# A change to a kernel

A Trainium2 kernel in Tile for eight cores. Each change is traced through the code before it is run; then its result is given, and at the end why.

## The inputs

From the reference program:

~~~python
kernel_name = 'mk_seq_postln_d1_jaxref_r8_dfd1be'
_drawn_inputs = setup_float32
def setup_float32(seed: int=0):
    np.random.seed(seed)
    _w = jnp.asarray
    def _L0_attn_setup():
        import jax, jax.numpy as jnp
        import numpy as np
        EPS = 1e-06
        def _rmsnorm(x, w):
            ms = jnp.mean(jnp.square(x), axis=-1, keepdims=True)
            return x * jax.lax.rsqrt(ms + EPS) * w
        key = jax.random.key(0)
        k1, k2, k3 = jax.random.split(key, 3)
        B, T, D = (4, 512, 128)
        d_inner = D
        x = jax.random.normal(k1, (B, T, D), dtype=jnp.float32)
        w_norm = jnp.ones((D,), dtype=jnp.float32)
        W_in = jax.random.normal(k2, (D, 3 * d_inner), dtype=jnp.float32) / np.sqrt(D)
        lambda_log = jnp.full((d_inner,), -0.5, dtype=jnp.float32)
        W_out = jax.random.normal(k3, (d_inner, D), dtype=jnp.float32) / np.sqrt(d_inner)
        return {'x': x, 'w_norm': w_norm, 'W_in': W_in, 'lambda_log': lambda_log, 'W_out': W_out}
    _L0_attn_in = _L0_attn_setup()
    def _L0_ffn_setup():
        import jax, jax.numpy as jnp
        import numpy as np
        HIDDEN = 128
        INTER = 256
        NUM_EXPERTS = 8
        TOPK = 2
        STD = 0.02
        key = jax.random.key(0)
        k1, k2, k3, k4 = jax.random.split(key, 4)
        return {'hidden_states': jax.random.normal(k1, (1, 256, HIDDEN), dtype=jnp.float32), 'w1': jax.random.normal(k2, (NUM_EXPERTS, 2 * INTER, HIDDEN), dtype=jnp.float32) * STD, 'w2': jax.random.normal(k3, (NUM_EXPERTS, HIDDEN, INTER), dtype=jnp.float32) * STD, 'router_w': jax.random.normal(k4, (NUM_EXPERTS, HIDDEN), dtype=jnp.float32) * STD}
    _L0_ffn_in = _L0_ffn_setup()
    _d = {'L0_attn_x': _L0_attn_in['x'], 'L0_attn_w_norm': _L0_attn_in['w_norm'], 'L0_attn_W_in': _L0_attn_in['W_in'], 'L0_attn_lambda_log': _L0_attn_in['lambda_log'], 'L0_attn_W_out': _L0_attn_in['W_out'], 'L0_ffn_w1': _L0_ffn_in['w1'], 'L0_ffn_w2': _L0_ffn_in['w2'], 'L0_ffn_router_w': _L0_ffn_in['router_w']}
    _x0 = _d['L0_attn_x']
    _d['L0_attn_x'] = jax.random.normal(jax.random.fold_in(jax.random.key(0), 1), (8, 1024, 128), dtype=_x0.dtype)
    del _x0
    return _d
def setup_float32(seed=0):
    import zlib
    import numpy as np
    out = dict(_drawn_inputs(seed))
    spreads = {'L0_attn_w_norm': (1.0, 0.6), 'L0_attn_lambda_log': (-0.5, 0.6)}
    factors = {'L0_ffn_w1': 8.0, 'L0_ffn_w2': 8.0, 'L0_ffn_router_w': 8.0}
    for name, (base, spread) in spreads.items():
        noise = np.random.default_rng([zlib.crc32(name.encode()), seed]).standard_normal(out[name].shape)
        drawn = base * np.exp(spread * noise) if base else spread * noise
        out[name] = jnp.asarray(drawn.astype(out[name].dtype))
    for name, factor in factors.items():
        out[name] = (out[name] * factor).astype(out[name].dtype)
    return out
def setup_inputs():
    return {k: jnp.asarray(v).astype(jnp.bfloat16) for k, v in setup_float32(0).items()}
~~~

## The kernel

This version passes the check below.

~~~python
import ml_dtypes
import numpy as np
import concourse.bass as bass
import concourse.tile as tile
from concourse import mybir
from concourse.libnrt import PhysicalAddress, get_dma_mask_from_physical, logical_to_physical_core_id
BF = mybir.dt.bfloat16
F32 = mybir.dt.float32
AF = mybir.ActivationFunctionType
OP = mybir.AluOpType
AX = mybir.AxisListType
ET = mybir.EngineType
NCH = 4
TC = 256
J = 2
P = 128
def input_shard_spec():
    return {"L0_attn_x": (("core_a", "core_b", "hbm"), None, None)}
def _route(arm, rank):
    node = getattr(arm.pa, "node_id", 0)
    tgt = int(logical_to_physical_core_id(arm.logical - rank, node))
    pa = PhysicalAddress.from_phys(tgt, node)
    return pa.pnc, pa.rid, get_dma_mask_from_physical(arm.pa.phys, tgt)
def _arrivals(arm):
    node = getattr(arm.pa, "node_id", 0)
    n = 0
    for r in range(1, 8):
        src = int(logical_to_physical_core_id(arm.logical + r, node))
        n += get_dma_mask_from_physical(src, arm.pa.phys).bit_count()
    return n
def kernel(tc, ins, outs):
    nc = tc.nc
    V, S, G, T = nc.vector, nc.scalar, nc.gpsimd, nc.tensor
    out = outs[0]
    x = ins["L0_attn_x"][0]
    PSUM = bass.MemoryType.PSUM
    cnp = np.zeros((P, P + J * 136), dtype=np.float32)
    cnp[:, :P] = np.eye(P)
    cnp[0, P:] = np.tile(np.concatenate([np.zeros(P), np.arange(8) * -4e-6]), J)
    cst_d = nc.inline_tensor(cnp.astype(ml_dtypes.bfloat16), name="cst_c")
    with (
        tc.tile_pool(name="const", bufs=1) as cst,
        tc.tile_pool(name="keep", bufs=NCH) as kp,
        tc.tile_pool(name="work", bufs=3) as wk,
        tc.tile_pool(name="sm", bufs=4) as sm,
        tc.tile_pool(name="dr", bufs=NCH, space=bass.MemoryType.DRAM) as dr,
        tc.tile_pool(name="psg", bufs=2, space=PSUM) as psg,
        tc.tile_pool(name="psy", bufs=2, space=PSUM) as psy,
        tc.tile_pool(name="pso", bufs=2, space=PSUM) as pso,
        tc.tile_pool(name="psm", bufs=2, space=PSUM) as psm,
    ):
        S.preload_act_table(AF.Gelu)
        xt = cst.tile([P, NCH, J, P], BF, name="xt")
        xv = x.rearrange("(c p j) d -> p c j d", c=NCH, p=P)
        cc_ = cst.tile([P, P + J * 136], BF, name="cc_")
        win = cst.tile([P, 384], BF, name="win")
        wn = cst.tile([P, 1], BF, name="wn")
        ll = cst.tile([P, 1], BF, name="ll")
        wout = cst.tile([P, P], BF, name="wout")
        rw = cst.tile([8, P], BF, name="rw")
        nc.sync.dma_start(xt[:, 0], xv[:, 0])
        nc.scalar.dma_start(cc_[:], cst_d[:, :])
        nc.sync.dma_start(wn[:], ins["L0_attn_w_norm"].rearrange("(p o) -> p o", o=1))
        nc.scalar.dma_start(win[:], ins["L0_attn_W_in"][:, :])
        nc.sync.dma_start(xt[:, 1:], xv[:, 1:])
        nc.scalar.dma_start(wout[:], ins["L0_attn_W_out"][:, :])
        nc.sync.dma_start(ll[:], ins["L0_attn_lambda_log"].rearrange("(p o) -> p o", o=1))
        nc.scalar.dma_start(rw[:], ins["L0_ffn_router_w"][:, :])
        w1n = cst.tile([P, 8, 4, P], BF, name="w1n")
        w2n = cst.tile([P, 8, 256], BF, name="w2n")
        w1v = ins["L0_ffn_w1"].rearrange("e (p b) d -> p e b d", p=P)
        w2v = ins["L0_ffn_w2"].rearrange("e h i -> h e i")
        for q in range(4):
            nc.sync.dma_start(w1n[:, 2 * q : 2 * q + 2], w1v[:, 2 * q : 2 * q + 2])
            if q % 2 == 0:
                nc.sync.dma_start(w2n[:, 2 * q : 2 * q + 4], w2v[:, 2 * q : 2 * q + 4])
        eye = cc_[:, :P]
        mhalf = cst.tile([P, J], F32, name="mhalf")
        G.memset(mhalf[:], -0.5)
        ones = cst.tile([1, P], BF, name="ones")
        G.memset(ones[:], 1.0)
        wins = cst.tile([P, 384], BF, name="wins")
        RX = cst.tile([P, 136], BF, name="RX")
        RXl = cst.tile([P, 8], BF, name="RXl")
        RH = cst.tile([P, 136], BF, name="RH")
        RHl = cst.tile([P, 8], BF, name="RHl")
        def setup_in():
            wnf = cst.tile([P, 1], F32, name="wnf")
            V.tensor_scalar(wnf[:], wn[:], float(np.sqrt(P)), None, OP.mult)
            V.tensor_scalar(wins[:], win[:], wnf[:], None, OP.mult)
        def setup_out():
            lt = cst.tile([P, 1], F32, name="lt")
            S.activation(lt[:], ll[:], AF.Tanh, scale=0.5)
            lq = cst.tile([P, 1], F32, name="lq")
            V.tensor_scalar(lq[:], lt[:], -0.125, -0.125, OP.mult, OP.add)
            V.tensor_scalar(RH[:, :P], wout[:], lq[:], None, OP.mult)
            V.tensor_scalar(RX[:, :P], eye, 2.0, None, OP.mult)
            rs = cst.tile([8, 1], F32, name="rws")
            V.tensor_reduce(rs[:], rw[:], axis=AX.X, op=OP.add)
            rm = cst.tile([8, 1], F32, name="rwm")
            V.tensor_scalar(rm[:], rs[:], 1.0 / P, None, OP.mult)
            rc = cst.tile([8, P], F32, name="rwc")
            V.tensor_scalar(rc[:], rw[:], rm[:], None, OP.subtract)
            hl = cst.tile([8, 2, P], BF, name="rwhl")
            V.tensor_copy(hl[:, 0], rc[:])
            V.tensor_tensor(hl[:, 1], rc[:], hl[:, 0], OP.subtract)
            pt = psm.tile([P, 16 + P], BF, name="rwp", tag="m")
            for i in range(2):
                T.transpose(pt[:, i * 8 : i * 8 + 8], hl[:, i], cc_[:8, :8])
            T.transpose(pt[:, 16:], RH[:, :P], eye)
            rT = cst.tile([P, 16 + P], BF, name="rT")
            V.tensor_copy(rT[:], pt[:])
            V.tensor_scalar(RX[:, P:], rT[:, 0:8], 2.0, None, OP.mult)
            V.tensor_scalar(RXl[:], rT[:, 8:16], 2.0, None, OP.mult)
            pw = psm.tile([P, 8], F32, name="pw", tag="m")
            T.matmul(pw[:], rT[:, 16:], rT[:, 0:8], start=True, stop=False)
            T.matmul(pw[:], rT[:, 16:], rT[:, 8:16], start=False, stop=True)
            V.tensor_copy(RH[:, P:], pw[:])
            V.tensor_tensor(RHl[:], pw[:], RH[:, P:], OP.subtract)
        WT = cst.tile([P, 8, 768], BF, name="WT")
        def weights(e):
            pw = psm.tile([P, 768], BF, name="pw", tag="m")
            for b in range(4):
                T.transpose(pw[:, b * P : (b + 1) * P], w1n[:, e, b], eye)
            for h in range(2):
                T.transpose(pw[:, 512 + h * P : 512 + (h + 1) * P], w2n[:, e, h * P : (h + 1) * P], eye)
            o1 = WT[:, e, 0:512].rearrange("d (p b) -> d p b", b=4)
            i1 = pw[:, 0:512].rearrange("d (b p) -> d p b", b=4)
            if e % 2 == 0:
                S.copy(o1, i1)
                V.tensor_copy(WT[:, e, 512:], pw[:, 512:])
            else:
                V.tensor_copy(o1, i1)
                S.copy(WT[:, e, 512:], pw[:, 512:])
        def w1T(e, gy, h):
            o = gy * 256 + h * P
            return WT[:, e, o : o + P]
        def w2T(e, h):
            return WT[:, e, 512 + h * P : 512 + (h + 1) * P]
        def inv_sqrt(dst, src, add):
            t = sm.tile([P, J], F32, name="isq")
            V.tensor_scalar(t[:], src, add, None, OP.add)
            G.tensor_tensor(dst, t[:], mhalf[:], OP.pow)
        recv = [cst.tile([P, 7, TC], BF, name=f"recv{c}") for c in range(NCH)]
        with tc.collective(
            replica_groups=[list(range(8))], shared_outs=[r[:] for r in recv], sems=NCH
        ) as cc:
            st = [dict() for _ in range(NCH)]
            def A1(c):
                ss = kp.tile([P, J], F32, name="ss")
                sq = wk.tile([P, J, P], BF, name="sq")
                S.activation(sq[:, 0], xt[:, c, 0], AF.Square, accum_out=ss[:, 0:1])
                V.scalar_tensor_tensor(sq[:, 1], xt[:, c, 1], 1.0, xt[:, c, 1], OP.mult, OP.mult, accum_out=ss[:, 1:2])
                rstd = kp.tile([P, J], F32, name="rstd")
                inv_sqrt(rstd[:], ss[:], P * 1e-6)
                st[c]["rstd"] = rstd
            def A2(c):
                rstd = st[c]["rstd"]
                xn = wk.tile([P, J, P], BF, name="xn")
                pt = psm.tile([P, 2, TC], BF, name="pt", tag="m")
                for j in range(J):
                    V.tensor_scalar(xn[:, j], xt[:, c, j], rstd[:, j : j + 1], None, OP.mult)
                    T.transpose(pt[:, 0, j * P : (j + 1) * P], xn[:, j], eye)
                for j in range(J):
                    T.transpose(pt[:, 1, j * P : (j + 1) * P], xt[:, c, j], eye)
                xnT = wk.tile([P, TC], BF, name="xnT")
                V.tensor_copy(xnT[:], pt[:, 0])
                rhs = xnT[:].rearrange("d (j p) -> d p j", j=J)
                pg = psg.tile([P, 2, TC], F32, name="pgA", tag="g")
                pv = psy.tile([P, TC], F32, name="pvA", tag="y")
                for k in range(3):
                    o = pv[:] if k == 2 else pg[:, k]
                    T.matmul(o.rearrange("e (p j) -> e p j", j=J), wins[:, k * P : (k + 1) * P], rhs,
                             start=k != 1, stop=k != 0)
                tg = wk.tile([P, 2, TC], F32, name="tg")
                S.activation(tg[:], pg[:], AF.Tanh, scale=0.5)
                gv = wk.tile([P, TC], F32, name="gv")
                S.activation(gv[:], pv[:], AF.Gelu)
                xT = kp.tile([P, TC], BF, name="xT")
                S.copy(xT[:], pt[:, 1])
                st[c].update(tg=tg, gv=gv, xT=xT)
            def A3(c):
                tg, gv = st[c]["tg"], st[c]["gv"]
                aa = kp.tile([P, TC], F32, name="aa")
                G.tensor_scalar(aa[:], tg[:, 0], 0.5, 0.5, OP.mult, OP.add)
                m1 = wk.tile([P, TC], F32, name="m1")
                V.scalar_tensor_tensor(m1[:], tg[:, 1], 1.0, gv[:], OP.add, OP.mult)
                un = kp.tile([P, TC], F32, name="un")
                V.scalar_tensor_tensor(un[:], tg[:, 0], -1.0, m1[:], OP.add, OP.mult)
                st[c].update(aa=aa, un=un)
            def B1(c):
                h = kp.tile([P, TC], BF, name="h")
                V.tensor_tensor_scan(h[:], st[c]["aa"][:], st[c]["un"][:],
                                     0.0 if c == 0 else st[c - 1]["h"][:, TC - 1 : TC], OP.mult, OP.add)
                st[c]["h"] = h
                pz = psm.tile([P, J, 136], F32, name="pz", tag="m")
                T.matmul(pz[:].rearrange("p j n -> p (j n)"), ones[:], cc_[0:1, P:], start=True, stop=False)
                hv = h[:].rearrange("e (p j) -> e j p", j=J)
                xT = st[c]["xT"]
                for j in range(J):
                    xl = xT[:, j * P : (j + 1) * P]
                    T.matmul(pz[:, j], xl, RX[:], start=False, stop=False)
                    T.matmul(pz[:, j, P:], xl, RXl[:], start=False, stop=False)
                for j in range(J):
                    T.matmul(pz[:, j], hv[:, j], RH[:], start=False, stop=False)
                    T.matmul(pz[:, j, P:], hv[:, j], RHl[:], start=False, stop=j == J - 1)
                st[c]["pz"] = pz
            def B2(c):
                pz = st[c]["pz"]
                bs = sm.tile([P, J, 6], F32, name="bs")
                mv = kp.tile([P, J, 2], F32, name="mv")
                for j in range(J):
                    V.bn_stats(bs[:, j], pz[:, j, :P])
                    V.bn_aggr(mv[:, j], bs[:, j])
                r1 = kp.tile([P, J], F32, name="r1")
                inv_sqrt(r1[:], mv[:, :, 1], 1e-5)
                st[c].update(mv=mv, r1=r1)
            def B3(c):
                pz, mv, r1 = st[c]["pz"], st[c]["mv"], st[c]["r1"]
                x1 = wk.tile([P, J, P], BF, name="x1")
                px = psm.tile([P, TC], BF, name="px", tag="m")
                for j in range(J):
                    V.tensor_scalar(x1[:, j], pz[:, j, :P], mv[:, j, 0:1], r1[:, j : j + 1], OP.subtract, OP.mult)
                    T.transpose(px[:, j * P : (j + 1) * P], x1[:, j], eye)
                l = kp.tile([P, J, 8], F32, name="l")
                V.tensor_tensor(l[:], pz[:, :, P:], r1[:].unsqueeze(2).broadcast_to([P, J, 8]), OP.mult)
                x1T = kp.tile([P, TC], BF, name="x1T")
                V.tensor_copy(x1T[:], px[:])
                st[c].update(x1T=x1T, l=l)
            def B4(c):
                l = st[c]["l"]
                bc = lambda t: t.broadcast_to([P, J, 8])
                m8 = sm.tile([P, J, 8], F32, name="m8")
                for j in range(J):
                    V.max(m8[:, j], l[:, j])
                z = sm.tile([P, J, 8], F32, name="z")
                V.tensor_tensor(z[:], l[:], bc(m8[:, :, 0:1]), OP.subtract)
                th = sm.tile([P, J, 8], F32, name="th")
                S.activation(th[:], z[:], AF.Tanh, scale=0.5)
                sel = kp.tile([P, J, 8], F32, name="sel")
                V.tensor_tensor(sel[:], l[:], bc(m8[:, :, 1:2]), OP.is_ge)
                st[c].update(th=th, sel=sel)
            def B5(c):
                th, sel = st[c]["th"], st[c]["sel"]
                den = sm.tile([P, J, 8], F32, name="den")
                V.tensor_scalar(den[:], th[:], -1.0, 1.0, OP.mult, OP.add)
                rden = sm.tile([P, J, 8], F32, name="rden")
                V.reciprocal(rden[:], den[:])
                ex = sm.tile([P, J, 8], F32, name="ex")
                V.scalar_tensor_tensor(ex[:], th[:], 1.0, rden[:], OP.add, OP.mult)
                sme = sm.tile([P, J], F32, name="sme")
                V.tensor_reduce(sme[:], ex[:], axis=AX.X, op=OP.add)
                rs = sm.tile([P, J], F32, name="rs")
                V.reciprocal(rs[:], sme[:])
                sx = sm.tile([P, J, 8], F32, name="sx")
                V.tensor_tensor(sx[:], sel[:], ex[:], OP.mult)
                cw = kp.tile([P, 8, J], BF, name="cw")
                V.tensor_tensor(cw[:].rearrange("p e j -> p j e"), sx[:], rs[:].unsqueeze(2).broadcast_to([P, J, 8]), OP.mult)
                st[c]["cw"] = cw
            def B6(c):
                cw = st[c]["cw"]
                pc = psm.tile([8 * J, P], BF, name="pc", tag="m")
                T.transpose(pc[:], cw[:].rearrange("p e j -> p (e j)"), eye)
                ct = sm.tile([8 * J, P], BF, name="ct")
                S.copy(ct[:], pc[:])
                cd = dr.tile([8 * J, P], BF, name="cd")
                nc.sync.dma_start(cd[:], ct[:])
                cbc = kp.tile([P, 8, TC], BF, name="cbc")
                nc.sync.dma_start(cbc[:].rearrange("p e t -> p (e t)"),
                                  cd[:].rearrange("a b -> (a b)").partition_broadcast(P))
                st[c]["cbc"] = cbc
            units = [(c, e) for c in range(NCH) for e in range(8)]
            us = [dict() for _ in units]
            def U_xs(i):
                c, e = units[i]
                x1T = st[c]["x1T"]
                xs = wk.tile([P, TC], BF, name="xs")
                if c == 0:
                    cb = psm.tile([P, TC], F32, name="cb", tag="m")
                    for j in range(J):
                        T.matmul(cb[:, j * P : (j + 1) * P], st[c]["cw"][:, e, j : j + 1].broadcast_to([P, P]), eye,
                                 start=j == 0, stop=j == J - 1)
                    V.tensor_tensor(xs[:], x1T[:], cb[:], OP.mult)
                elif e % 2:
                    G.tensor_tensor(xs[:], x1T[:], st[c]["cbc"][:, e], OP.mult)
                else:
                    V.tensor_tensor(xs[:], x1T[:], st[c]["cbc"][:, e], OP.mult)
                us[i]["xs"] = xs
            def U_g(i):
                c, e = units[i]
                pg = psg.tile([P, 2, TC], F32, name="pg", tag="g")
                for h in range(2):
                    T.matmul(pg[:, h], w1T(e, 0, h), st[c]["x1T"][:], start=h == 0, stop=h == 1)
                sg = wk.tile([P, 2, TC], BF, name="sg")
                S.activation(sg[:], pg[:], AF.Silu)
                us[i]["sg"] = sg
            def U_y(i):
                c, e = units[i]
                py = psy.tile([P, 2, TC], F32, name="py", tag="y")
                for h in range(2):
                    T.matmul(py[:, h], w1T(e, 1, h), us[i]["xs"][:], start=h == 0, stop=h == 1)
                us[i]["py"] = py
            def U_gg(i):
                gg = wk.tile([P, 2, TC], BF, name="gg")
                V.tensor_tensor(gg[:], us[i]["py"][:], us[i]["sg"][:], OP.mult)
                us[i]["gg"] = gg
            def U_o(i):
                c, e = units[i]
                gg = us[i]["gg"]
                if e == 0:
                    po = pso.tile([P, J, P], F32, name="po", tag="o")
                    st[c]["po"] = po
                    for j in range(J):
                        T.matmul(po[:, j], st[c]["x1T"][:, j * P : (j + 1) * P], eye, start=j == 0, stop=False)
                po = st[c]["po"]
                for j in range(J):
                    for h in range(2):
                        T.matmul(po[:, j], gg[:, h, j * P : (j + 1) * P], w2T(e, h),
                                 start=False, stop=(e == 7 and h == 1 and j == J - 1))
            def L1(c):
                po = st[c]["po"]
                bs = sm.tile([P, J, 6], F32, name="bs")
                mv = kp.tile([P, J, 2], F32, name="mv2")
                for j in range(J):
                    V.bn_stats(bs[:, j], po[:, j])
                    V.bn_aggr(mv[:, j], bs[:, j])
                r2 = kp.tile([P, J], F32, name="r2")
                inv_sqrt(r2[:], mv[:, :, 1], 1e-5)
                st[c].update(mv2=mv, r2=r2)
            def L2(c):
                po, mv, r2 = st[c]["po"], st[c]["mv2"], st[c]["r2"]
                ot = kp.tile([P, J, P], BF, name="ot")
                for j in range(J):
                    V.tensor_scalar(ot[:, j], po[:, j], mv[:, j, 0:1], r2[:, j : j + 1], OP.subtract, OP.mult)
                ov = out.rearrange("b (c p j) d -> c p b (j d)", c=NCH, p=P)[c]
                for arm in tc.SwitchCoreId([ET.Pool, ET.SP], n=128):
                    rank = arm.logical % 8
                    if rank:
                        pid, rid, mask = _route(arm, rank)
                        cc.remote_dma(
                            recv[c][:, rank - 1], ot[:].rearrange("p j d -> p (j d)"),
                            remote_sem=cc.sems[c], pid=pid, routing_id=rid, dma_engine_mask=mask,
                        )
                    else:
                        if c == 0:
                            cc.wait_entry_barrier(synchronizes=[recv[c][:]])
                        cc.wait_inc(cc.sems[c], _arrivals(arm), acquire=[recv[c][:]])
                        nc.sync.dma_start(ov[:, 0], ot[:].rearrange("p j d -> p (j d)"))
                        nc.sync.dma_start(ov[:, 1:], recv[c][:])
            A1(0)
            setup_in()
            for c in range(1, NCH):
                A1(c)
            A2(0)
            A3(0)
            setup_out()
            A2(1)
            B1(0)
            A3(1)
            A2(2)
            B2(0)
            A3(2)
            A2(3)
            A3(3)
            S.preload_act_table(AF.Silu)
            B3(0)
            weights(0)
            B4(0)
            weights(1)
            B5(0)
            B1(1)
            weights(2)
            B2(1)
            weights(3)
            B3(1)
            B4(1)
            weights(4)
            B5(1)
            B6(1)
            hooks = {}
            for c in range(NCH):
                b = 8 * c
                if c == 0:
                    hooks.setdefault(1, []).append(lambda: weights(5))
                    hooks.setdefault(2, []).append(lambda: weights(6))
                    hooks.setdefault(3, []).append(lambda: weights(7))
                if c + 2 < NCH:
                    for k, f in enumerate([B1, B2, B3, B4, B5, B6]):
                        hooks.setdefault(b + k + 1, []).append(lambda f=f, c=c: f(c + 2))
                hooks.setdefault(b + 10, []).append(lambda c=c: L1(c))
                hooks.setdefault(b + 11, []).append(lambda c=c: L2(c))
            N = len(units)
            U_xs(0)
            for i in range(N + 4):
                if i < N:
                    U_g(i)
                    if i + 1 < N:
                        U_xs(i + 1)
                    U_y(i)
                for f in hooks.get(i, []):
                    f()
                if 0 <= i - 1 < N:
                    U_gg(i - 1)
                    U_o(i - 1)
~~~

## The check

Each version is built for the chip and then run in the instruction-level simulator with its race detector on. The run must end, and the outputs must be finite and agree with the reference within bounds. A version can fail by a data race, a semaphore race, a deadlock, NaN or inf, wrong values, a read of memory that it has not written, or a refusal by the build. The simulator fills memory that was never written with NaN and refuses most reads of bytes that still belong to an earlier tile. Tile gives a tile its slot at its first write; tiles of one tag take their slots in the order in which the code first writes them, while other ready work may be reordered; a deadlock over slots is found when the kernel is built.

## Change 1, to the kernel above

~~~diff
--- before.py
+++ after.py
@@ -49,7 +49,6 @@
         tc.tile_pool(name="pso", bufs=2, space=PSUM) as pso,
         tc.tile_pool(name="psm", bufs=2, space=PSUM) as psm,
     ):
-        S.preload_act_table(AF.Gelu)
         xt = cst.tile([P, NCH, J, P], BF, name="xt")
         xv = x.rearrange("(c p j) d -> p c j d", c=NCH, p=P)
         cc_ = cst.tile([P, P + J * 136], BF, name="cc_")
@@ -60,126 +59,142 @@
         rw = cst.tile([8, P], BF, name="rw")
         nc.sync.dma_start(xt[:, 0], xv[:, 0])
         nc.scalar.dma_start(cc_[:], cst_d[:, :])
+        nc.sync.dma_start(win[:], ins["L0_attn_W_in"][:, :])
         nc.sync.dma_start(wn[:], ins["L0_attn_w_norm"].rearrange("(p o) -> p o", o=1))
-        nc.scalar.dma_start(win[:], ins["L0_attn_W_in"][:, :])
         nc.sync.dma_start(xt[:, 1:], xv[:, 1:])
-        nc.scalar.dma_start(wout[:], ins["L0_attn_W_out"][:, :])
+        nc.sync.dma_start(rw[:], ins["L0_ffn_router_w"][:, :])
         nc.sync.dma_start(ll[:], ins["L0_attn_lambda_log"].rearrange("(p o) -> p o", o=1))
-        nc.scalar.dma_start(rw[:], ins["L0_ffn_router_w"][:, :])
+        nc.sync.dma_start(wout[:], ins["L0_attn_W_out"][:, :])
         w1n = cst.tile([P, 8, 4, P], BF, name="w1n")
         w2n = cst.tile([P, 8, 256], BF, name="w2n")
-        w1v = ins["L0_ffn_w1"].rearrange("e (p b) d -> p e b d", p=P)
+        w1v = ins["L0_ffn_w1"].rearrange("e (b p) d -> p e b d", p=P)
         w2v = ins["L0_ffn_w2"].rearrange("e h i -> h e i")
         for q in range(4):
             nc.sync.dma_start(w1n[:, 2 * q : 2 * q + 2], w1v[:, 2 * q : 2 * q + 2])
             if q % 2 == 0:
                 nc.sync.dma_start(w2n[:, 2 * q : 2 * q + 4], w2v[:, 2 * q : 2 * q + 4])
         eye = cc_[:, :P]
-        mhalf = cst.tile([P, J], F32, name="mhalf")
-        G.memset(mhalf[:], -0.5)
         ones = cst.tile([1, P], BF, name="ones")
         G.memset(ones[:], 1.0)
+        mhalf = cst.tile([P, 8], F32, name="mhalf")
+        G.memset(mhalf[:], -0.5)
         wins = cst.tile([P, 384], BF, name="wins")
         RX = cst.tile([P, 136], BF, name="RX")
         RXl = cst.tile([P, 8], BF, name="RXl")
         RH = cst.tile([P, 136], BF, name="RH")
         RHl = cst.tile([P, 8], BF, name="RHl")
+        su = {}
         def setup_in():
             wnf = cst.tile([P, 1], F32, name="wnf")
             V.tensor_scalar(wnf[:], wn[:], float(np.sqrt(P)), None, OP.mult)
             V.tensor_scalar(wins[:], win[:], wnf[:], None, OP.mult)
-        def setup_out():
+        def setup_a():
+            G.tensor_scalar(RX[:, :P], eye, 2.0, None, OP.mult)
+            rj = cst.tile([8, P], F32, name="rwj")
+            rm = cst.tile([8, 1], F32, name="rwm")
+            S.activation(rj[:], rw[:], AF.Copy, scale=1.0 / P, accum_out=rm[:])
+            rc = cst.tile([8, P], F32, name="rwc")
+            G.tensor_scalar(rc[:], rw[:], rm[:], None, OP.subtract)
+            hl = cst.tile([8, 2, P], BF, name="rwhl")
+            G.tensor_copy(hl[:, 0], rc[:])
+            G.tensor_tensor(hl[:, 1], rc[:], hl[:, 0], OP.subtract)
             lt = cst.tile([P, 1], F32, name="lt")
             S.activation(lt[:], ll[:], AF.Tanh, scale=0.5)
             lq = cst.tile([P, 1], F32, name="lq")
             V.tensor_scalar(lq[:], lt[:], -0.125, -0.125, OP.mult, OP.add)
             V.tensor_scalar(RH[:, :P], wout[:], lq[:], None, OP.mult)
-            V.tensor_scalar(RX[:, :P], eye, 2.0, None, OP.mult)
-            rs = cst.tile([8, 1], F32, name="rws")
-            V.tensor_reduce(rs[:], rw[:], axis=AX.X, op=OP.add)
-            rm = cst.tile([8, 1], F32, name="rwm")
-            V.tensor_scalar(rm[:], rs[:], 1.0 / P, None, OP.mult)
-            rc = cst.tile([8, P], F32, name="rwc")
-            V.tensor_scalar(rc[:], rw[:], rm[:], None, OP.subtract)
-            hl = cst.tile([8, 2, P], BF, name="rwhl")
-            V.tensor_copy(hl[:, 0], rc[:])
-            V.tensor_tensor(hl[:, 1], rc[:], hl[:, 0], OP.subtract)
+            su["hl"] = hl
+        def setup_b():
+            hl = su["hl"]
             pt = psm.tile([P, 16 + P], BF, name="rwp", tag="m")
             for i in range(2):
                 T.transpose(pt[:, i * 8 : i * 8 + 8], hl[:, i], cc_[:8, :8])
             T.transpose(pt[:, 16:], RH[:, :P], eye)
             rT = cst.tile([P, 16 + P], BF, name="rT")
             V.tensor_copy(rT[:], pt[:])
-            V.tensor_scalar(RX[:, P:], rT[:, 0:8], 2.0, None, OP.mult)
-            V.tensor_scalar(RXl[:], rT[:, 8:16], 2.0, None, OP.mult)
+            su["rT"] = rT
+        def setup_c():
+            rT = su["rT"]
+            G.tensor_scalar(RX[:, P:], rT[:, 0:8], 2.0, None, OP.mult)
+            G.tensor_scalar(RXl[:], rT[:, 8:16], 2.0, None, OP.mult)
             pw = psm.tile([P, 8], F32, name="pw", tag="m")
             T.matmul(pw[:], rT[:, 16:], rT[:, 0:8], start=True, stop=False)
             T.matmul(pw[:], rT[:, 16:], rT[:, 8:16], start=False, stop=True)
             V.tensor_copy(RH[:, P:], pw[:])
             V.tensor_tensor(RHl[:], pw[:], RH[:, P:], OP.subtract)
         WT = cst.tile([P, 8, 768], BF, name="WT")
-        def weights(e):
+        def weights(e, eng=None):
             pw = psm.tile([P, 768], BF, name="pw", tag="m")
             for b in range(4):
                 T.transpose(pw[:, b * P : (b + 1) * P], w1n[:, e, b], eye)
             for h in range(2):
                 T.transpose(pw[:, 512 + h * P : 512 + (h + 1) * P], w2n[:, e, h * P : (h + 1) * P], eye)
-            o1 = WT[:, e, 0:512].rearrange("d (p b) -> d p b", b=4)
-            i1 = pw[:, 0:512].rearrange("d (b p) -> d p b", b=4)
-            if e % 2 == 0:
-                S.copy(o1, i1)
-                V.tensor_copy(WT[:, e, 512:], pw[:, 512:])
+            if eng is V:
+                V.tensor_copy(WT[:, e], pw[:])
             else:
-                V.tensor_copy(o1, i1)
-                S.copy(WT[:, e, 512:], pw[:, 512:])
+                S.copy(WT[:, e], pw[:])
         def w1T(e, gy, h):
             o = gy * 256 + h * P
             return WT[:, e, o : o + P]
         def w2T(e, h):
             return WT[:, e, 512 + h * P : 512 + (h + 1) * P]
         def inv_sqrt(dst, src, add):
-            t = sm.tile([P, J], F32, name="isq")
-            V.tensor_scalar(t[:], src, add, None, OP.add)
-            G.tensor_tensor(dst, t[:], mhalf[:], OP.pow)
+            sh = list(src.shape)
+            n = int(np.prod(sh[1:]))
+            t = sm.tile([P, n], F32, name="isq")
+            tv = t[:] if len(sh) == 2 else t[:].rearrange("p (c j) -> p c j", c=sh[1])
+            mv_ = mhalf[:, :n] if len(sh) == 2 else mhalf[:, :n].rearrange("p (c j) -> p c j", c=sh[1])
+            G.tensor_scalar(tv, src, add, None, OP.add)
+            G.tensor_tensor(dst, tv, mv_, OP.pow)
         recv = [cst.tile([P, 7, TC], BF, name=f"recv{c}") for c in range(NCH)]
         with tc.collective(
             replica_groups=[list(range(8))], shared_outs=[r[:] for r in recv], sems=NCH
         ) as cc:
             st = [dict() for _ in range(NCH)]
-            def A1(c):
-                ss = kp.tile([P, J], F32, name="ss")
-                sq = wk.tile([P, J, P], BF, name="sq")
-                S.activation(sq[:, 0], xt[:, c, 0], AF.Square, accum_out=ss[:, 0:1])
-                V.scalar_tensor_tensor(sq[:, 1], xt[:, c, 1], 1.0, xt[:, c, 1], OP.mult, OP.mult, accum_out=ss[:, 1:2])
-                rstd = kp.tile([P, J], F32, name="rstd")
-                inv_sqrt(rstd[:], ss[:], P * 1e-6)
-                st[c]["rstd"] = rstd
-            def A2(c):
-                rstd = st[c]["rstd"]
-                xn = wk.tile([P, J, P], BF, name="xn")
+            ss_ = cst.tile([P, NCH, J], F32, name="ss_")
+            rstd_ = cst.tile([P, NCH, J], F32, name="rstd_")
+            def sumsq(c, eng):
+                for j in range(J):
+                    sq = wk.tile([P, P], BF, name="sq")
+                    if eng is V:
+                        V.scalar_tensor_tensor(sq[:], xt[:, c, j], 1.0, xt[:, c, j], OP.mult, OP.mult,
+                                               accum_out=ss_[:, c, j : j + 1])
+                    else:
+                        S.activation(sq[:], xt[:, c, j], AF.Square, accum_out=ss_[:, c, j : j + 1])
+            def rst(c, n=1):
+                inv_sqrt(rstd_[:, c : c + n], ss_[:, c : c + n], P * 1e-6)
+            def xnorm(c, eng):
+                xn = kp.tile([P, J, P], BF, name="xn")
+                for j in range(J):
+                    eng.tensor_scalar(xn[:, j], xt[:, c, j], rstd_[:, c, j : j + 1], None, OP.mult)
+                st[c]["xn"] = xn
+            def xtr(c):
                 pt = psm.tile([P, 2, TC], BF, name="pt", tag="m")
                 for j in range(J):
-                    V.tensor_scalar(xn[:, j], xt[:, c, j], rstd[:, j : j + 1], None, OP.mult)
-                    T.transpose(pt[:, 0, j * P : (j + 1) * P], xn[:, j], eye)
+                    T.transpose(pt[:, 0, j * P : (j + 1) * P], st[c]["xn"][:, j], eye)
                 for j in range(J):
                     T.transpose(pt[:, 1, j * P : (j + 1) * P], xt[:, c, j], eye)
-                xnT = wk.tile([P, TC], BF, name="xnT")
+                xnT = kp.tile([P, TC], BF, name="xnT")
                 V.tensor_copy(xnT[:], pt[:, 0])
-                rhs = xnT[:].rearrange("d (j p) -> d p j", j=J)
+                st[c].update(xnT=xnT, pt=pt)
+            def proj(c):
+                rhs = st[c]["xnT"][:].rearrange("d (j p) -> d p j", j=J)
                 pg = psg.tile([P, 2, TC], F32, name="pgA", tag="g")
                 pv = psy.tile([P, TC], F32, name="pvA", tag="y")
                 for k in range(3):
                     o = pv[:] if k == 2 else pg[:, k]
                     T.matmul(o.rearrange("e (p j) -> e p j", j=J), wins[:, k * P : (k + 1) * P], rhs,
                              start=k != 1, stop=k != 0)
-                tg = wk.tile([P, 2, TC], F32, name="tg")
+                tg = kp.tile([P, 2, TC], F32, name="tg")
                 S.activation(tg[:], pg[:], AF.Tanh, scale=0.5)
-                gv = wk.tile([P, TC], F32, name="gv")
+                gv = kp.tile([P, TC], F32, name="gv")
                 S.activation(gv[:], pv[:], AF.Gelu)
+                st[c].update(tg=tg, gv=gv)
+            def xTcopy(c):
                 xT = kp.tile([P, TC], BF, name="xT")
-                S.copy(xT[:], pt[:, 1])
-                st[c].update(tg=tg, gv=gv, xT=xT)
-            def A3(c):
+                S.copy(xT[:], st[c]["pt"][:, 1])
+                st[c]["xT"] = xT
+            def gates(c):
                 tg, gv = st[c]["tg"], st[c]["gv"]
                 aa = kp.tile([P, TC], F32, name="aa")
                 G.tensor_scalar(aa[:], tg[:, 0], 0.5, 0.5, OP.mult, OP.add)
@@ -188,60 +203,75 @@
                 un = kp.tile([P, TC], F32, name="un")
                 V.scalar_tensor_tensor(un[:], tg[:, 0], -1.0, m1[:], OP.add, OP.mult)
                 st[c].update(aa=aa, un=un)
-            def B1(c):
+            def B_scan(c):
                 h = kp.tile([P, TC], BF, name="h")
                 V.tensor_tensor_scan(h[:], st[c]["aa"][:], st[c]["un"][:],
                                      0.0 if c == 0 else st[c - 1]["h"][:, TC - 1 : TC], OP.mult, OP.add)
                 st[c]["h"] = h
+            def B_zx(c):
                 pz = psm.tile([P, J, 136], F32, name="pz", tag="m")
                 T.matmul(pz[:].rearrange("p j n -> p (j n)"), ones[:], cc_[0:1, P:], start=True, stop=False)
-                hv = h[:].rearrange("e (p j) -> e j p", j=J)
-                xT = st[c]["xT"]
-                for j in range(J):
-                    xl = xT[:, j * P : (j + 1) * P]
+                for j in range(J):
+                    xl = st[c]["xT"][:, j * P : (j + 1) * P]
                     T.matmul(pz[:, j], xl, RX[:], start=False, stop=False)
                     T.matmul(pz[:, j, P:], xl, RXl[:], start=False, stop=False)
+                st[c]["pz"] = pz
+            def B_z(c):
+                pz = st[c]["pz"]
+                hv = st[c]["h"][:].rearrange("e (p j) -> e j p", j=J)
                 for j in range(J):
                     T.matmul(pz[:, j], hv[:, j], RH[:], start=False, stop=False)
                     T.matmul(pz[:, j, P:], hv[:, j], RHl[:], start=False, stop=j == J - 1)
-                st[c]["pz"] = pz
-            def B2(c):
-                pz = st[c]["pz"]
+            def ln(c, src, k):
                 bs = sm.tile([P, J, 6], F32, name="bs")
-                mv = kp.tile([P, J, 2], F32, name="mv")
-                for j in range(J):
-                    V.bn_stats(bs[:, j], pz[:, j, :P])
+                mv = kp.tile([P, J, 2], F32, name="mv" + k)
+                for j in range(J):
+                    V.bn_stats(bs[:, j], src[:, j, :P])
+                for j in range(J):
                     V.bn_aggr(mv[:, j], bs[:, j])
-                r1 = kp.tile([P, J], F32, name="r1")
-                inv_sqrt(r1[:], mv[:, :, 1], 1e-5)
-                st[c].update(mv=mv, r1=r1)
-            def B3(c):
-                pz, mv, r1 = st[c]["pz"], st[c]["mv"], st[c]["r1"]
-                x1 = wk.tile([P, J, P], BF, name="x1")
+                r = kp.tile([P, J], F32, name="r" + k)
+                inv_sqrt(r[:], mv[:, :, 1], 1e-5)
+                st[c].update({"mv" + k: mv, "r" + k: r})
+            def norm(c, src, k, dst, engs):
+                mv, r = st[c]["mv" + k], st[c]["r" + k]
+                if S in engs:
+                    nm = sm.tile([P, J], F32, name="nm")
+                    V.scalar_tensor_tensor(nm[:], mv[:, :, 0], -1.0, r[:], OP.mult, OP.mult)
+                for j in range(J):
+                    if engs[j] is S:
+                        S.activation(dst[:, j], src[:, j, :P], AF.Identity, scale=r[:, j : j + 1], bias=nm[:, j : j + 1])
+                    else:
+                        V.tensor_scalar(dst[:, j], src[:, j, :P], mv[:, j, 0:1], r[:, j : j + 1], OP.subtract, OP.mult)
+            def B_ln(c):
+                ln(c, st[c]["pz"], "1")
+            def B_norm(c):
+                x1 = kp.tile([P, J, P], BF, name="x1")
+                l = kp.tile([P, J, 8], F32, name="l")
+                norm(c, st[c]["pz"], "1", x1, [S, V] if c == 0 else [S, S])
+                V.tensor_tensor(l[:], st[c]["pz"][:, :, P:], st[c]["r1"][:].unsqueeze(2).broadcast_to([P, J, 8]), OP.mult)
+                st[c].update(x1=x1, l=l)
+            def B_x1T(c):
                 px = psm.tile([P, TC], BF, name="px", tag="m")
                 for j in range(J):
-                    V.tensor_scalar(x1[:, j], pz[:, j, :P], mv[:, j, 0:1], r1[:, j : j + 1], OP.subtract, OP.mult)
-                    T.transpose(px[:, j * P : (j + 1) * P], x1[:, j], eye)
-                l = kp.tile([P, J, 8], F32, name="l")
-                V.tensor_tensor(l[:], pz[:, :, P:], r1[:].unsqueeze(2).broadcast_to([P, J, 8]), OP.mult)
+                    T.transpose(px[:, j * P : (j + 1) * P], st[c]["x1"][:, j], eye)
                 x1T = kp.tile([P, TC], BF, name="x1T")
                 V.tensor_copy(x1T[:], px[:])
-                st[c].update(x1T=x1T, l=l)
-            def B4(c):
+                st[c]["x1T"] = x1T
+            bc = lambda t: t.broadcast_to([P, J, 8])
+            def B_r1(c):
                 l = st[c]["l"]
-                bc = lambda t: t.broadcast_to([P, J, 8])
-                m8 = sm.tile([P, J, 8], F32, name="m8")
+                m8 = kp.tile([P, J, 8], F32, name="m8")
                 for j in range(J):
                     V.max(m8[:, j], l[:, j])
                 z = sm.tile([P, J, 8], F32, name="z")
                 V.tensor_tensor(z[:], l[:], bc(m8[:, :, 0:1]), OP.subtract)
-                th = sm.tile([P, J, 8], F32, name="th")
+                th = kp.tile([P, J, 8], F32, name="th")
                 S.activation(th[:], z[:], AF.Tanh, scale=0.5)
-                sel = kp.tile([P, J, 8], F32, name="sel")
+                st[c].update(th=th, m8=m8)
+            def B_r2(c):
+                th, l, m8 = st[c]["th"], st[c]["l"], st[c]["m8"]
+                sel = sm.tile([P, J, 8], F32, name="sel")
                 V.tensor_tensor(sel[:], l[:], bc(m8[:, :, 1:2]), OP.is_ge)
-                st[c].update(th=th, sel=sel)
-            def B5(c):
-                th, sel = st[c]["th"], st[c]["sel"]
                 den = sm.tile([P, J, 8], F32, name="den")
                 V.tensor_scalar(den[:], th[:], -1.0, 1.0, OP.mult, OP.add)
                 rden = sm.tile([P, J, 8], F32, name="rden")
@@ -257,10 +287,9 @@
                 cw = kp.tile([P, 8, J], BF, name="cw")
                 V.tensor_tensor(cw[:].rearrange("p e j -> p j e"), sx[:], rs[:].unsqueeze(2).broadcast_to([P, J, 8]), OP.mult)
                 st[c]["cw"] = cw
-            def B6(c):
-                cw = st[c]["cw"]
+            def B_ct(c):
                 pc = psm.tile([8 * J, P], BF, name="pc", tag="m")
-                T.transpose(pc[:], cw[:].rearrange("p e j -> p (e j)"), eye)
+                T.transpose(pc[:], st[c]["cw"][:].rearrange("p e j -> p (e j)"), eye)
                 ct = sm.tile([8 * J, P], BF, name="ct")
                 S.copy(ct[:], pc[:])
                 cd = dr.tile([8 * J, P], BF, name="cd")
@@ -270,6 +299,7 @@
                                   cd[:].rearrange("a b -> (a b)").partition_broadcast(P))
                 st[c]["cbc"] = cbc
             units = [(c, e) for c in range(NCH) for e in range(8)]
+            N = len(units)
             us = [dict() for _ in units]
             def U_xs(i):
                 c, e = units[i]
@@ -281,17 +311,15 @@
                         T.matmul(cb[:, j * P : (j + 1) * P], st[c]["cw"][:, e, j : j + 1].broadcast_to([P, P]), eye,
                                  start=j == 0, stop=j == J - 1)
                     V.tensor_tensor(xs[:], x1T[:], cb[:], OP.mult)
-                elif e % 2:
+                else:
                     G.tensor_tensor(xs[:], x1T[:], st[c]["cbc"][:, e], OP.mult)
-                else:
-                    V.tensor_tensor(xs[:], x1T[:], st[c]["cbc"][:, e], OP.mult)
                 us[i]["xs"] = xs
             def U_g(i):
                 c, e = units[i]
                 pg = psg.tile([P, 2, TC], F32, name="pg", tag="g")
                 for h in range(2):
                     T.matmul(pg[:, h], w1T(e, 0, h), st[c]["x1T"][:], start=h == 0, stop=h == 1)
-                sg = wk.tile([P, 2, TC], BF, name="sg")
+                sg = wk.tile([P, 2, TC], BF, name="sg", bufs=4)
                 S.activation(sg[:], pg[:], AF.Silu)
                 us[i]["sg"] = sg
             def U_y(i):
@@ -299,10 +327,8 @@
                 py = psy.tile([P, 2, TC], F32, name="py", tag="y")
                 for h in range(2):
                     T.matmul(py[:, h], w1T(e, 1, h), us[i]["xs"][:], start=h == 0, stop=h == 1)
-                us[i]["py"] = py
-            def U_gg(i):
                 gg = wk.tile([P, 2, TC], BF, name="gg")
-                V.tensor_tensor(gg[:], us[i]["py"][:], us[i]["sg"][:], OP.mult)
+                V.tensor_tensor(gg[:], py[:], us[i]["sg"][:], OP.mult)
                 us[i]["gg"] = gg
             def U_o(i):
                 c, e = units[i]
@@ -317,21 +343,14 @@
                     for h in range(2):
                         T.matmul(po[:, j], gg[:, h, j * P : (j + 1) * P], w2T(e, h),
                                  start=False, stop=(e == 7 and h == 1 and j == J - 1))
-            def L1(c):
-                po = st[c]["po"]
-                bs = sm.tile([P, J, 6], F32, name="bs")
-                mv = kp.tile([P, J, 2], F32, name="mv2")
-                for j in range(J):
-                    V.bn_stats(bs[:, j], po[:, j])
-                    V.bn_aggr(mv[:, j], bs[:, j])
-                r2 = kp.tile([P, J], F32, name="r2")
-                inv_sqrt(r2[:], mv[:, :, 1], 1e-5)
-                st[c].update(mv2=mv, r2=r2)
-            def L2(c):
-                po, mv, r2 = st[c]["po"], st[c]["mv2"], st[c]["r2"]
+            def L_ln(c):
+                ln(c, st[c]["po"], "2")
+            def L_norm(c):
                 ot = kp.tile([P, J, P], BF, name="ot")
-                for j in range(J):
-                    V.tensor_scalar(ot[:, j], po[:, j], mv[:, j, 0:1], r2[:, j : j + 1], OP.subtract, OP.mult)
+                norm(c, st[c]["po"], "2", ot, [S, V] if c == NCH - 1 else [S, S])
+                st[c]["ot"] = ot
+            def L_send(c):
+                ot = st[c]["ot"]
                 ov = out.rearrange("b (c p j) d -> c p b (j d)", c=NCH, p=P)[c]
                 for arm in tc.SwitchCoreId([ET.Pool, ET.SP], n=128):
                     rank = arm.logical % 8
@@ -347,58 +366,85 @@
                         cc.wait_inc(cc.sems[c], _arrivals(arm), acquire=[recv[c][:]])
                         nc.sync.dma_start(ov[:, 0], ot[:].rearrange("p j d -> p (j d)"))
                         nc.sync.dma_start(ov[:, 1:], recv[c][:])
-            A1(0)
-            setup_in()
-            for c in range(1, NCH):
-                A1(c)
-            A2(0)
-            A3(0)
-            setup_out()
-            A2(1)
-            B1(0)
-            A3(1)
-            A2(2)
-            B2(0)
-            A3(2)
-            A2(3)
-            A3(3)
-            S.preload_act_table(AF.Silu)
-            B3(0)
-            weights(0)
-            B4(0)
-            weights(1)
-            B5(0)
-            B1(1)
-            weights(2)
-            B2(1)
-            weights(3)
-            B3(1)
-            B4(1)
-            weights(4)
-            B5(1)
-            B6(1)
-            hooks = {}
-            for c in range(NCH):
-                b = 8 * c
-                if c == 0:
-                    hooks.setdefault(1, []).append(lambda: weights(5))
-                    hooks.setdefault(2, []).append(lambda: weights(6))
-                    hooks.setdefault(3, []).append(lambda: weights(7))
-                if c + 2 < NCH:
-                    for k, f in enumerate([B1, B2, B3, B4, B5, B6]):
-                        hooks.setdefault(b + k + 1, []).append(lambda f=f, c=c: f(c + 2))
-                hooks.setdefault(b + 10, []).append(lambda c=c: L1(c))
-                hooks.setdefault(b + 11, []).append(lambda c=c: L2(c))
-            N = len(units)
-            U_xs(0)
-            for i in range(N + 4):
-                if i < N:
-                    U_g(i)
-                    if i + 1 < N:
-                        U_xs(i + 1)
-                    U_y(i)
-                for f in hooks.get(i, []):
-                    f()
-                if 0 <= i - 1 < N:
-                    U_gg(i - 1)
-                    U_o(i - 1)
+            with tc.manual_schedule(engines={ET.PE, ET.Activation, ET.DVE, ET.Pool}):
+                S.preload_act_table(AF.Gelu)
+                sumsq(0, V)
+                rst(0)
+                setup_in()
+                xnorm(0, V)
+                xtr(0)
+                proj(0)
+                sumsq(1, V)
+                rst(1)
+                xTcopy(0)
+                setup_a()
+                gates(0)
+                B_scan(0)
+                xnorm(1, V)
+                xtr(1)
+                setup_b()
+                setup_c()
+                sumsq(2, S)
+                sumsq(3, S)
+                rst(2, 2)
+                B_zx(0)
+                B_z(0)
+                proj(1)
+                B_ln(0)
+                xTcopy(1)
+                gates(1)
+                xnorm(2, G)
+                xnorm(3, G)
+                B_norm(0)
+                xtr(2)
+                B_x1T(0)
+                B_r1(0)
+                proj(2)
+                xTcopy(2)
+                weights(0)
+                B_r2(0)
+                xtr(3)
+                proj(3)
+                xTcopy(3)
+                U_xs(0)
+                weights(1)
+                S.preload_act_table(AF.Silu)
+                U_g(0)
+                U_xs(1)
+                U_g(1)
+                hooks = [[] for _ in range(N + 8)]
+                def hook(i, f, *a):
+                    hooks[i].append((f, a))
+                BS = [B_scan, B_zx, B_z, B_ln, B_norm, B_x1T, B_r1, B_r2, B_ct]
+                hook(0, weights, 2, None)
+                hook(1, weights, 3, V)
+                hook(2, weights, 4, None)
+                hook(3, weights, 5, None)
+                hook(4, weights, 6, None)
+                hook(5, weights, 7, None)
+                for k, (f, d) in enumerate([(B_scan, 0), (B_zx, 0), (B_z, 0), (B_ln, 1), (B_norm, 2), (B_x1T, 2), (B_r1, 2), (B_r2, 3), (B_ct, 3)]):
+                    hook(d, f, 1)
+                hook(4, gates, 2)
+                hook(5, gates, 3)
+                for c in range(2, NCH):
+                    b = 8 * (c - 2) + 6
+                    for f, d in [(B_scan, 0), (B_zx, 1), (B_z, 1), (B_ln, 2), (B_norm, 3), (B_x1T, 4), (B_r1, 4), (B_r2, 5), (B_ct, 6)]:
+                        hook(b + d, f, c)
+                for c in range(NCH):
+                    hook(8 * c + 9, L_ln, c)
+                    hook(8 * c + 10, L_norm, c)
+                    hook(8 * c + 11, L_send, c)
+                for i in range(N + 4):
+                    if i + 2 < N:
+                        if units[i + 2][0] == 0:
+                            U_xs(i + 2)
+                    if i < N:
+                        U_y(i)
+                        if i + 2 < N:
+                            U_g(i + 2)
+                            if units[i + 2][0] != 0:
+                                U_xs(i + 2)
+                    for f, a in hooks[i]:
+                        f(*a)
+                    if 0 <= i - 1 < N:
+                        U_o(i - 1)
~~~

### Trace

1. The hunks, in order.
 - The Gelu preload moves into `tc.manual_schedule(...)` over PE, Activation, DVE and Pool.
 - Loads of `win`, `rw` and `wout` move to `nc.sync`; `w1v` goes from `(p b)` to `(b p)`.
 - `mhalf` grows to [P, 8].
 - `setup_out` splits into `setup_a/b/c`, with parts on Pool and Scalar.
 - `weights(e, eng)` copies all 768 columns with one engine.
 - `inv_sqrt` takes 2-D or 3-D sources and does its add on Pool.
 - A1–A3 become `sumsq`, `rst`, `xnorm`, `xtr`, `proj`, `xTcopy`, `gates`; `ss_` and `rstd_` are shared constants.
 - B1–B6 become nine functions; `ln` and `norm` are shared with the tail.
 - `U_xs` for c > 0 uses Pool only; `sg` gets 4 buffers; `gg` moves into `U_y`.
 - The order of calls is rewritten: `U_g` and `U_xs` run two units ahead, and `weights(2..7)` become hooks 0..5.

2. Is the weight layout still right? With `"e (b p) d -> p e b d"`, row b*128+p lands at partition p, block b. The transpose puts it in column b*128+p of `pw`. `V.tensor_copy(WT[:, e], pw[:])` keeps that order, so `o = gy * 256 + h * P` selects the same rows as before. `pw` is 768*2 = 1536 bytes, inside one 2 KiB bank. The layout holds.

3. The new operands. `G.tensor_scalar(RX[:, :P], eye, ...)`, the `rc`/`hl` operations and the `RX`/`RXl` tails touch SBUF only (`rT` is an SBUF copy), so Pool never meets PSUM. In `inv_sqrt`, `ss_[:, 2:4]` is [P, 2, 2], n = 4, and both `tv` and `mv_` are viewed as [P, 2, 2]. `mv[:, :, 1]` is [P, 2], n = 2, and takes the 2-D path. `norm` on Scalar gives r*x - mean*r, with `nm` written just above. Shapes agree.

4. Can tag "m", with two slots, lock up when engines follow code order? `pt0` and `pt1` come first. `xTcopy(0)` precedes `xtr(1)`, so `rwp` can take `pt0`'s slot. `setup_c`'s `pw` comes while `pt1` waits for `xTcopy(1)`. `rwp` has already been released by `V.tensor_copy(rT[:], pt[:])`, and slots come from a free pool, so `pw` can take that one. `pz0` follows after `pw`'s two readers; `xTcopy(1)` frees `pt1` before `xtr(2)`; `B_norm(0)` frees `pz0` before `px`; `xTcopy(2)` comes before `weights(0)` and `xtr(3)`. No cycle is needed there.

5. The same tag in the loop. `pz1` is opened at hook 0 and read last by `B_norm(1)` at hook 2. Between them come `cb` for units 3 and 4 and `pw` for experts 3 and 4, each read at once, through the other slot. For c = 2, `B_zx` is at hook 7 and `B_norm` at 9; no `cb` exists by then. Tag "o": `po1` starts at i = 9 and `po2` at i = 17, after `L_norm(0)` at 10. Nothing circular is printed.

6. Who writes `WT[:, e]` before the first `U_g` of expert e? Before the loop: `weights(0)`, `weights(1)`, then `U_g(0)` and `U_g(1)`. Those two are covered.

7. Trip i = 0. `units[2]` is (0, 2), so `U_xs(2)` runs, then `U_y(0)`, then `if i + 2 < N: U_g(i + 2)`, which is `U_g(2)`. It issues `T.matmul(pg[:, h], w1T(e, 0, h), ...)`, reading `WT[:, 2, 0:256]`. Only afterwards does `for f, a in hooks[i]: f(*a)` run `hook(0, weights, 2, None)`. Up to that matmul, the only writes to `WT` are rows 0 and 1.

8. Could dependency tracking turn this round? Dependencies come from the order in which the instructions are traced. The matmul is traced first, so the later copy into `WT[:, 2]` becomes a write after a read and is held behind it. PE is also in the manual schedule. The read therefore sees bytes with no writer on any schedule. `WT` is in `const`, with one buffer, and has its slot from `weights(0)`, so the address is valid but those columns are untouched.

9. Is it one trip only? i = 1 reads expert 3 before `weights(3)` at hook 1; i = 2 reads expert 4 before hook 2; so on to i = 5, with expert 7 before hook 5. All six are one step late. At i = 6, `U_g(8)` uses expert 0, which is written. `U_y(2)` at i = 2 and `U_o(2)` at i = 3 come after hook 0, so only the gate half is hit. The old order ran `weights(5..7)` at hooks 1..3 with `U_g(i)` at i, several trips ahead.

10. The remaining lookaheads. `U_g(8)` at i = 6 needs `x1T` of chunk 1, made at hook 2, and `U_xs(8)` needs `cbc`, made at hook 3. For chunk 2, `B_x1T` is at hook 10 and `B_ct` at 12, before i = 14. For chunk 3 these are 18 and 20, before i = 22. `gates(2)` at 4 precedes `B_scan(2)` at 6. `L_send(3)` at hook 35 is the last trip of `range(36)`. These are covered.

11. Weighing. The certain fault is `U_g(2)` at i = 0 reading `WT[:, 2, 0:256]` before anything has written it. Those bytes are the simulator's NaN, which would go through Silu into `sg`, `gg` and `po` if the read were let through; the cause and first event is the unwritten read. A slot deadlock at build is less likely, given step 4. The forecast is a failure by a read of never-written memory, with NaN as the alternative label.

Verdict before the run: it reads memory that it has not written, or goes out of bounds (chance of passing: 3 in 100).

### Result

The version read memory that it had not written, or went out of bounds.

~~~text
concourse.bass_interp.WorkerFailure: Worker process crashed during simulation: 1 (exit code 1), 2 (exit code 1), 3 (exit code 1), 4 (exit code 1), 5 (exit code 1), 6 (exit code 1), 7 (exit code 1), 8 (exit code 1)
Worker 1 raised RuntimeError: Attempt to read data for sbuf tensor WT_152 (id: 22) accessed memory that's uninitialized
(The other workers' errors are in this exception's `raised`, and on stderr.)
~~~

## Trying a fix

Steps 7 and 9 found it: worker 1's "WT_152 (id: 22)" is `WT`, read uninitialized by `U_g(2)` at trip 0, with experts 3 to 7 equally late. Each `weights(e)` must precede `U_g(e)`, so expert 2 goes before the loop and experts 3 to 7 into hooks 0 to 4.

~~~diff
--- before.py
+++ after.py
@@ -413,14 +413,14 @@
                 U_xs(1)
                 U_g(1)
+                weights(2)
                 hooks = [[] for _ in range(N + 8)]
                 def hook(i, f, *a):
                     hooks[i].append((f, a))
                 BS = [B_scan, B_zx, B_z, B_ln, B_norm, B_x1T, B_r1, B_r2, B_ct]
-                hook(0, weights, 2, None)
-                hook(1, weights, 3, V)
-                hook(2, weights, 4, None)
-                hook(3, weights, 5, None)
-                hook(4, weights, 6, None)
-                hook(5, weights, 7, None)
+                hook(0, weights, 3, V)
+                hook(1, weights, 4, None)
+                hook(2, weights, 5, None)
+                hook(3, weights, 6, None)
+                hook(4, weights, 7, None)
                 for k, (f, d) in enumerate([(B_scan, 0), (B_zx, 0), (B_z, 0), (B_ln, 1), (B_norm, 2), (B_x1T, 2), (B_r1, 2), (B_r2, 3), (B_ct, 3)]):
                     hook(d, f, 1)
~~~

Hook i now writes expert i + 3, and trip i + 1 reads it; expert 2 is written before trip 0. Tag "m" keeps two slots: beside `pz` of chunk 1, each `cb` and `pw` is still read at once through the other slot, so no cycle appears. Tile sizes are unchanged. The remaining risk is a value error or a race in the send phase that the crash hid; the lookaheads recount cleanly, so passing is likely. Chance of passing: 88 in 100.

The patched version passed the check.

The pass confirms that the order of `weights` against `U_g` was the fault, and it shows no second one behind the crash; the patched version was not run on a chip. The patch cures the order and keeps the two-unit lookahead. It gives up placing expert 2's transposes and copy inside trip 0: they now stand before the loop. Experts 3 to 7 have moved one hook earlier, and the code shows no further late writer of `WT`.

## Why change 1 failed

The deciding rule comes from code and message together: a read orders itself only behind writes traced before it, and here there is none.

In the original passing kernel, `U_g(i)` ran at its own trip i and `weights(5)` to `weights(7)` at hooks 1 to 3, well ahead.

The result on a chip would be wrong too (not run): by the code's order PE would multiply whatever bytes lay in those columns, giving wrong gates.

The trace in hindsight. The forecast was right. Step 7 decided it, by setting `U_g(i + 2)` against the later `for f, a in hooks[i]: f(*a)`; step 9's count of six late experts, 2 to 7, recounts correctly.

The result settles the slot doubt of steps 4 and 5 for this build: a deadlock over slots is found when the kernel is built, and this version got as far as simulation. The lookaheads of step 10 are unchanged in the patched version, so they held in the simulator. Step 8's tracing order agrees with the first result and with the pass.

To carry over. When a software pipeline is made to look further ahead, recompute for every hooked producer the trip and the place within the trip where its first reader is now issued, since a hook run at the end of trip i is too late for a read moved into trip i.
